# Relational graph network with edge-masked attention and feature normalisation

A Trainium2 kernel in raw Bass, and a series of changes to it. Each change is traced through the code, then its result is given.

Each layer multiplies gathered edge tiles in `grow` by one-hot matrices on the tensor engine, into `ps` banks 6 and 7, and the vector engine adds the products into the group sums `hn`. Between layers, `turn_sums` transposes `hn` into PSUM banks, `take_turned` applies the maximum with zero into `hB`, `make_x` multiplies blocks of `hB` by the weights of three edge types at a time, and `take_made` adds the bias into `xst`, which the sync engine stores to DRAM for the next layer's gathers. Some of this work is done early, inside a layer's turns, and edge counts are accumulated in banks 0 to 4 beside the tiles. After the last layer the nodes are normalised, scored against each other under the edge mask, weighted and normalised again. Semaphore counts such as `s_tn`, `s_feat`, `s_xm`, `s_xe` and `s_add` order the engines on each bank and buffer.

## The inputs

The reference program's inputs, by name, type and shape:

~~~text
x: float32 [3125, 128]
src: int32 [103125]
dst: int32 [103125]
edge_type_9: int32 [103125]
L0_gnn_weights: float32 [3, 9, 128, 128]
L0_gnn_biases: float32 [3, 9, 128]
L1_gnn_beta: float32 [1]
~~~

## The kernel

This version passes the check below. Parts that the changes do not touch are left out, as marked.

~~~python
from contextlib import ExitStack
import concourse.bass as bass
from concourse import mybir
F32 = mybir.dt.float32
BF16 = mybir.dt.bfloat16
F16 = mybir.dt.float16
I32 = mybir.dt.int32
I16 = mybir.dt.int16
ALU = mybir.AluOpType
ACT = mybir.ActivationFunctionType
AX = mybir.AxisListType
P = 128
U = 8
HALF = 4
RB = 102
GR = 62
BODY = 24
PAIRS = 8
SLOTS = 4
BIG = 1.0e30
EPS = 1e-05
X0 = 6
KR = 28
KS = 14
ROW_BIT = 15
DIGIT = 11
ROW = 12
WHOLE = 1023
def gnn_program(nc, x, src, dst, edge_type, weights, biases, beta, out):
    N, D = x.shape
    E = src.shape[0]
    L, R = weights.shape[0], weights.shape[1]
    NB = -(-N // P)
    NP = NB * P
    LAST = N - (NB - 1) * P
    RF = R * D
    ET = -(-E // (P * U)) * U
    FULL = E // ET
    REST = E - FULL * ET
    assert D == P and FULL == P - 1
    MB = -(-N // RB)
    NK = MB + 1
    PAD_ROW = MB * RB
    NT = -(-((E + MB * (P - 1)) // P) // BODY) * BODY
    TURNS = NT // BODY
    KW = NT + BODY
    GT = -(-E // P)
    LAP = MB - 1
    ROUNDS = GT // GR
    assert GT + LAP <= NT and ROUNDS * GR == GT and GR >= LAP + BODY and NT % PAIRS == 0 and PAIRS % SLOTS == 0
    SLOT_SHIFT = 16
    SLOT_MUL = -(-(1 << SLOT_SHIFT) // GR)
    assert GT * SLOT_MUL < 1 << 24 and all(t * SLOT_MUL >> SLOT_SHIFT == t // GR for t in range(GT))
    HN = -(-MB // SLOTS)
    TC = -(-NT // P)
    PW = P + 32
    SLO = [max(0, P * c - 32) for c in range(TC)]
    SHI = [min(GT, P * c + P) for c in range(TC)]
    assert LAP <= 32
    CP = 332
    EP = ET - CP
    HW = NT // 2
    ROW_SHIFT = 19
    ROW_MUL = -(-(1 << ROW_SHIFT) // RB)
    BLOCK_SHIFT = 10
    NINTH_SHIFT = 13
    NINTH_MUL = -(-(1 << NINTH_SHIFT) // R)
    JB = 5
    JOINT_MUL = -(-(1 << BLOCK_SHIFT) // JB)
# ... lines 70 to 72 left out
    assert CP <= REST and EP % KR == 0 and KR % KS == 0 and HW <= 512 and NT <= 1 << DIGIT
    assert BODY % PAIRS == 0 and BODY % U == 0 and U == 2 * SLOTS and ET <= KW and NT % SLOTS == 0
    assert R * NP < 1 << ROW_BIT and RB <= P and ROW_BIT + 7 <= 2 * DIGIT and NB % JB == 0 and PAD_ROW <= NP
    G3 = 3 * D
    XC = RF // G3
    XU = 5
    XB = 3
    XQ = NB * XC
    assert NB % XU == 0 and RF % G3 == 0
    XN = NB // XU
    BANKS = -(-NP // 512)
    assert BANKS == 7
    WIDTH = [min(512, NP - 512 * c) for c in range(BANKS)]
    EARLY = NB // XU - 1
    BLOCKS = [range(XU * k, XU * k + XU) for k in range(EARLY)]
    LATE_BLOCKS = range(XU * EARLY, NB)
    REACH = [P * XU * (k + 1) // RB + 1 if P * XU * (k + 1) % RB else P * XU * (k + 1) // RB for k in range(EARLY)]
    GROUPS = [range(REACH[k - 1] if k else 0, REACH[k]) for k in range(EARLY)]
    CUT = P * XU * EARLY // RB
    LATE_GROUPS, AGAIN_GROUPS = range(CUT, MB), range(0, CUT)
    AGAIN_BLOCKS = range(0, XU * EARLY)
    AT_TURN = [-(-(REACH[k] * NT // MB + BODY) // BODY) for k in range(EARLY)]
    PIECES = [1] * (NB - 1) + [XC]
    PAIR_BANKS, ALL_BANKS = (6, 7), (5, 6, 7)
    EARLY_STORES = [EARLY + PIECES[b] for b in LATE_BLOCKS]
    ALL_STORES = [EARLY + n for n in EARLY_STORES]
    assert AT_TURN[-1] < TURNS and all(a < b for a, b in zip(AT_TURN, AT_TURN[1:]))
    STORE_AT = {}
    for k in range(EARLY):
        for j, b in enumerate(BLOCKS[k]):
            STORE_AT[AT_TURN[k] * BODY + 12 + 2 * j] = b
    assert len(STORE_AT) == len(AGAIN_BLOCKS) and max(STORE_AT) < GT
    CG = NB // JB
    CW = JB * RB
    assert CG <= 8 - XB and CW <= 512 and SLOTS * D <= 512
    CB = 10
    CR = 5
    CTURNS = -(-NT // CB)
    CQ = CTURNS * CB
    QUIET = {TURNS * l + i for l in range(L) for i in (0, TURNS - 1)} - {0}
    CELLS_IN = [n for n in range(L * TURNS) if n not in QUIET]
    assert CTURNS <= len(CELLS_IN) and CELLS_IN[CTURNS - 1] < L * TURNS - 8
    CELLS_IN = {n: k for k, n in enumerate(CELLS_IN[0:CTURNS])}
    LAST_USE = NT - SLOTS
    assert GT + LAP <= LAST_USE
    assert CB % CR == 0 and CQ + CR < KW
    PARTS = [[] for _ in range(BODY)]
    for n in range(CG * CB):
        PARTS[n * BODY // (CG * CB)].append((n // CG, n % CG))
    BL = 3
    SC = BL * P
    CHUNKS = -(-NB // BL)
    SB = [min(BL, NB - BL * c) for c in range(CHUNKS)]
    SR = [min(P, MB * RB - P * (BL * c + n - 1)) for c, n in enumerate(SB)]
    SW = [P * (n - 1) + w for n, w in zip(SB, SR)]
    SK = CHUNKS * NB
    JL = 5
    SLICES = SK // JL
    VW = D + 1
    assert NB % JL == 0 and SC <= 512 and BL * VW <= 512 and SR[-1] >= LAST
    assert all(w == P for w in SR[:-1]) and SB[-1] == 1
    TO_TURN, TO_TOP, TO_SHIFT, LEAD = 2, 3, 5, NB + 7
    TO_PV, TO_OUT = LEAD + 2, LEAD + 4
    RING = 38
    assert RING >= TO_PV + 2
    table = nc.dram_tensor("scattered_edges", (P * NT, 1), I32, kind="Internal").ap()
    xts = [nc.dram_tensor("x_of_type", (R * NP, D), F32, kind="Internal").ap()]
    xts += [nc.dram_tensor(f"x_of_type_in_layer{l}", (R * NP, D), F32, kind="Internal").ap() for l in range(1, L)]
    counts = nc.dram_tensor("edge_counts", (NB, P, NP), F32, kind="Internal").ap()
    absent = nc.dram_tensor("edge_absent", (NB, P, NP), BF16, kind="Internal").ap()
    with ExitStack() as ctx:
        def sb(name, shape, dt=F32):
            return ctx.enter_context(nc.sbuf_tensor(name, shape, dt))
        def sem(name):
            return ctx.enter_context(nc.semaphore(name))
        nodes = sb("nodes", [P, NB, D + 1])
        wsb = sb("wsb", [P, L * R, D])
        bias = sb("bias", [P, L * RF])
        hB = sb("hB", [P, NP])
        ident = sb("ident", [P, P])
        negi = sb("negi", [P, P], BF16)
        diag = sb("diag", [P, 3 * P], BF16)
        zerob = sb("zerob", [P, 512], BF16)
        ones = sb("ones", [P, P])
        iota_w = sb("iota_w", [P, RB])
# ... lines 158 to 165 left out
        ends = sb("ends", [P, MB], I32)
        betab = sb("betab", [P, 1])
        big = sb("big", [P, 1])
        oh = sb("oh", [P, U, P])
# ... lines 170 to 180 left out
        REGION = 26900
        region = sb("region", [P, REGION])
        used = [0]
        def part(words, dt=F32):
            a = region[:, used[0]:used[0] + words]
            used[0] += words
            assert used[0] <= REGION, used[0]
            return a if dt == F32 else a.bitcast(dt)
        HALF_ET = ET // 2
        RAISE = float(1 << 17)
# ... lines 191 to 208 left out
        HALF_TURNS = CTURNS // 2
# ... lines 210 to 219 left out
        best = (pos, rowf[:, 0:ET])
        bias_t, ones_3 = bias[:, 0:RF // 2].bitcast(BF16), bias[:, RF // 2:RF // 2 + P // 2].bitcast(BF16)
        tmps = (blk[:, 0:most], wide[:, 0:most], rowf[:, 0:most], tab[:, 0:most].bitcast(F32))
        srci, dsti, typei = key1[:, 0:ET].bitcast(I32), key2[:, 0:ET].bitcast(I32), b7[:, 0:ET]
# ... lines 224 to 254 left out
        ps = ctx.enter_context(nc.psum_tensor("ps", [P, 8, 512], F32))
# ... lines 256 to 321 left out
        UNITS, CONSTANTS, BIAS_PARTS = 15, 21, 33
        block = ctx.enter_context(nc.Block())
        def values_of(eng, a, k, most, n, least=0):
            return nc.values_load_multi_w_load_instructions(
                a[0:1, bass.ds(k * n, n)], engines=[eng.engine], min_val=least, max_val=most)[1]
        def sums_at(k):
            return nc.values_load_multi_w_load_instructions(
                blkt[0:1, bass.ds(k * SLOTS, SLOTS)], engines=[mybir.EngineType.DVE], min_val=0, max_val=(MB - 1) * D,
                skip_runtime_bounds_check_because="blkt holds D times a group from 0 to MB - 1, made in this program")[1]
        def steps_at(k):
            both = nc.values_load_multi_w_load_instructions(
                steps_of[0:1, k, 0:PAIRS + PAIRS // SLOTS], engines=[mybir.EngineType.PE], min_val=0, max_val=(GR - 1) * D,
                skip_runtime_bounds_check_because="steps_of holds D times a tile's number modulo GR, and tiles due from 1 "
                                                  "to GT, made in this program")[1]
            return both[0:PAIRS], both[PAIRS:]
        def banks_at(k):
            return nc.values_load_multi_w_load_instructions(
                banks_due[k // HALF_TURNS][0:1, k % HALF_TURNS, :], engines=[mybir.EngineType.PE], min_val=0, max_val=CG * MB,
                skip_runtime_bounds_check_because="banks_due holds CG times a group's number from 1 to MB, made in this "
                                                  "program")[1]
        def reg_wait(eng, s, value):
            eng.wait_ge(s, value)
            eng.nop(nofuse=True)
        @block.vector
        def _(dve):
            steps = [0]
            def step(ins, mark=None):
                steps[0] += 1
                ins.then_inc(s_d, 1)
                dve.wait_ge(s_d, steps[0])
                if mark:
                    marks[mark] = steps[0]
# ... lines 354 to 371 left out
            H = 2 * NK
# ... lines 373 to 456 left out
            def halves(n):
                return slice(n * HW, (n + 1) * HW)
# ... lines 459 to 494 left out
            MIDWAY = range(8, 8 + 2 * (13 + TC), 2)
# ... lines 496 to 515 left out
            def load_lanes(l):
                dve.wait_ge(s_ln, 1 + l)
            def one_hot(t):
                ins = nc_.tensor_scalar(oh[:, t % U, 0:RB], iota_r, rowf[:, t % NT:t % NT + 1], None, ALU.is_equal)
                if t % SLOTS == SLOTS - 1:
                    ins.then_inc(s_oh, 1)
            def cell_hots(q):
                nc_.tensor_scalar(cl[:, q % CR, :], lane_h, key1[:, q:q + 1], None, ALU.is_equal)
                nc_.tensor_scalar(cr[:, q % CR, :], lane_h[:, 0:CW], key2[:, q:q + 1], None, ALU.is_equal).then_inc(s_co, 1)
# ... lines 525 to 537 left out
            step(nc_.tensor_scalar(g, g, (1 << ROW_BIT) - 1, None, ALU.bitwise_and))
            step(nc_.tensor_scalar(g, g, float(R * NP - 1), None, ALU.min))
            nc_.tensor_copy(rowf[:, NT:KW], rowf[:, 0:BODY])
            step(nc_.tensor_scalar(v, g, 7, None, ALU.arith_shift_right))
            step(nc_.tensor_scalar(w, g, P - 1, None, ALU.bitwise_and))
# ... lines 543 to 551 left out
            step(nc_.scalar_tensor_tensor(out=key2[:, 0:NT], in0=v, scalar=float(RB), in1=rowf[:, 0:NT],
                                          op0=ALU.mult, op1=ALU.add))
            step(nc_.tensor_scalar(wide[:, 0:NT], rowf[:, 0:NT], 0.0, 10000.0, ALU.min, ALU.mult))
            step(nc_.tensor_tensor(key2[:, 0:NT], key2[:, 0:NT], wide[:, 0:NT], ALU.add))
            step(nc_.tensor_scalar(wide[:, 0:NT], rowf[:, 0:NT], RB - 0.5, 10000.0, ALU.is_gt, ALU.mult))
# ... lines 557 to 565 left out
            def take_tiles(l, i):
                first, cells = NT * l, CELLS_IN.get(TURNS * l + i)
                for u in range(min(BODY, LAST_USE - i * BODY)):
                    n, t = divmod(u, SLOTS)
                    if t == 0:
                        bs = sums_at(i * (BODY // SLOTS) + n)
                        dve.wait_ge(s_used, (first + i * BODY + u) // SLOTS + 1)
                    if i * BODY + u + U < NT:
                        one_hot(first + i * BODY + u + U)
                    for q, c in PARTS[u] if cells is not None else ():
                        if c == 1:
                            dve.wait_ge(s_ct, cells * CB + q + 1)
                            cell_hots(cells * CB + q + CR - 1)
                    dve.wait_ge(s_add, i * BODY + (first + u + 2 * SLOTS))
                    h = hn[0:RB, bass.ds(bs[t], D)]
                    nc_.tensor_tensor(h, h, ps[0:RB, 6 + n % 2, t * D:(t + 1) * D],
                                      ALU.add).then_inc(s_add, 1 if i * BODY + u < LAST_USE - 1 else 1 + NT - LAST_USE)
            turned, made, stored = [0], [0], [0] * XU
            def take_turned(groups, banks, relu=True):
                for j, g in enumerate(range(groups[0], groups[-1] + 1, SLOTS)):
                    lo, hi = g * RB, min(g + SLOTS, groups[-1] + 1) * RB
                    dve.wait_ge(s_tn, turned[0] + 1)
                    summed = ps[:, banks[j % len(banks)], 0:hi - lo]
                    if relu:
                        ins = nc_.tensor_scalar(hB[:, lo:hi], summed, 0.0, None, ALU.max)
                    else:
                        ins = nc_.tensor_copy(hB[:, lo:hi], summed)
                    ins.then_inc(s_feat, 1)
                    turned[0] += 1
            def take_made(l, blocks, banks, clear=False):
                for j, (b, c) in enumerate((b, c) for b in blocks for c in range(XC)):
                    u = b % XU
                    if c == 0:
                        if stored[u]:
                            dve.wait_ge(s_xd[u], 16 * stored[u])
                        stored[u] += PIECES[b]
                    dve.wait_ge(s_xm, made[0] + 1)
                    nc_.tensor_tensor(xst[:, u, c * G3:(c + 1) * G3], ps[:, banks[j % len(banks)], 0:G3],
                                      bias[:, l * RF + c * G3:l * RF + (c + 1) * G3], ALU.add).then_inc(s_xe, 1)
                    made[0] += 1
                    if clear and c == 1:
                        n = b - blocks[0]
                        ins = nc_.memset(hn[0:RB, n * MB * D // len(blocks):(n + 1) * MB * D // len(blocks)], 0.0)
                if clear:
                    step(ins)
            for l in range(L):
                if l:
                    take_turned(LATE_GROUPS, ALL_BANKS)
                    take_made(l, LATE_BLOCKS, ALL_BANKS)
                    for u in range(U):
                        one_hot(NT * l + u)
                    take_turned(AGAIN_GROUPS, ALL_BANKS)
                    take_made(l, AGAIN_BLOCKS, ALL_BANKS, clear=True)
                    load_lanes(l)
                for i in range(0, TURNS):
                    if l < L - 1 and i in AT_TURN:
                        k = AT_TURN.index(i)
                        take_turned(GROUPS[k], PAIR_BANKS)
                        take_made(l + 1, BLOCKS[k], PAIR_BANKS)
                    take_tiles(l, i)
            take_turned(range(MB), ALL_BANKS, relu=False)
            def moments(z, b):
                return nc_.bn_stats(stats[:, b, :], z[:, b, 0:D])
            def gather_moments():
                for b in range(NB):
                    ins = nc_.bn_aggr(mv[:, b, :], stats[:, b, :])
                step(ins)
            T0 = 3
            for b in range(0, NB, 4):
                n = min(4, NB - b)
                dve.wait_ge(s_t, T0 + b // 4 + 1)
                ins = nc_.tensor_tensor(nodes[:, b:b + n, 0:D], nodes[:, b:b + n, 0:D],
                                        ps[:, b // 4, 0:n * P].rearrange("p (b d) -> p b d", b=n), ALU.add)
            step(ins, "added")
            for b in range(NB):
                ins = moments(nodes, b)
# ... lines 642 to 655 left out
            for c in range(BANKS):
                dve.wait_ge(s_ut, c + 1)
                nc_.tensor_scalar(hA[:, 512 * c:512 * c + WIDTH[c]], hB[:, 512 * c:512 * c + WIDTH[c]], betab[:, 0:1],
                                  None, ALU.mult).then_inc(s_bt, 1)
            def keep_max(a):
                c, j = divmod(a, NB)
                w = SW[c]
                dve.wait_ge(s_ev, a + 1)
                best = run[:, c % 2, 0:w]
                if j == 0:
                    nc_.tensor_copy(best, ring[:, a % RING, 0:w]).then_inc(s_mx, 1)
                else:
                    dve.wait_ge(s_mx, a)
                    nc_.tensor_tensor(best, best, ring[:, a % RING, 0:w], ALU.max).then_inc(s_mx, 1)
            def find_top(c):
                n, w = SB[c], SR[c]
                wide_ = P if n > 1 else w
                dve.wait_ge(s_tr, c + 1)
                step(nc_.tensor_reduce(top[0:w, BL * c:BL * c + n],
                                       ps[0:w, 6, 0:n * P].rearrange("p (b m) -> p b m", b=n),
                                       AX.X, ALU.max, negate=True))
                nc_.tensor_tensor(spread[0:w, 0:n * wide_].rearrange("p (b m) -> p b m", b=n),
                                  ident[0:w, 0:wide_].unsqueeze(1).to_broadcast([w, n, wide_]),
                                  top[0:w, BL * c:BL * c + n].unsqueeze(2).to_broadcast([w, n, wide_]),
                                  ALU.mult).then_inc(s_dg, 1)
            def shifted(b):
                c, j = divmod(b, NB)
                if j == 0:
                    dve.wait_ge(s_sh, c + 1)
                s_ = ring[:, b % RING, 0:SW[c]]
                nc_.tensor_tensor(s_, s_, shift[:, c % 2, 0:SW[c]], ALU.add).then_inc(s_bs, 1)
            def weighted(b):
                c, j = divmod(b, NB)
                k = b // JL
                if b % JL == 0:
                    dve.wait_ge(s_cl[k % 3], 16 * (k // 3 + 1))
                dve.wait_ge(s_be, b + 1)
                e = ring[:, b % RING, 0:SW[c]]
                nc_.scalar_tensor_tensor(out=e, in0=e, scalar=1.0, in1=ct[:, k % 3, j % JL, 0:SW[c]],
                                         op0=ALU.min, op1=ALU.mult).then_inc(s_bw, 1)
            outs = [0]
            def sums_of(c):
                return ps[0:SR[c], 4 + c % 2, 0:SB[c] * VW].rearrange("p (t w) -> p t w", w=VW)
            def finish(c, part_):
# ... lines 700 to 718 left out
                elif part_ == 3:
                    for t in range(n):
                        ins = nc_.bn_aggr(mv[0:w, b0 + t, :], stats[0:w, b0 + t, :])
                else:
                    ins = nc_.tensor_scalar(mv[:, 0:b0 + n, 1], mv[:, 0:b0 + n, 1], EPS, None, ALU.add)
                    marks["var2"] = steps[0] + 1
# ... lines 725 to 727 left out
            FULL_C = CHUNKS - 1
            for i in range(SK + LEAD + 1):
# ... lines 730 to 738 left out
                c, o = divmod(i - NB - TO_OUT, NB)
                if 0 <= c < FULL_C and o < (5 if c == FULL_C - 1 else 4):
                    finish(c, o)
            def normed(b, w=P):
                return nc_.tensor_scalar(fin[0:w, b, :], fin[0:w, b, :], mv[0:w, b, 0:1], mv[0:w, b, 1:2],
                                         ALU.subtract, ALU.mult)
            NF = BL * FULL_C
# ... lines 746 to 754 left out
            finish(FULL_C, 2)
            for b in range(8, 10):
                ins = normed(b)
            ins.then_inc(s_res, 1)
            finish(FULL_C, 3)
            dve.wait_ge(s_d, outs[0])
            step(nc_.tensor_scalar(mv[:, NF:NB, 1], mv[:, NF:NB, 1], EPS, None, ALU.add), "var3")
            for b in range(10, NF):
                ins = normed(b)
                if b % XU == XU - 1:
                    ins.then_inc(s_res, 1)
            dve.wait_ge(s_a, 3)
            step(nc_.reciprocal(mv[:, NF:NB, 1], mv[:, NF:NB, 1]))
            normed(NF, SR[FULL_C]).then_inc(s_res, 1)
        @block.sync
        def _(sp):
            sp.wait_ge(s_d, marks["cleared"])
            for a, t in ((src, srci), (dst, dsti), (edge_type, typei)):
                for lo, hi in ((0, 112), (112, FULL)):
                    sp.dma_start(t[lo:hi, :], a[lo * ET:hi * ET].rearrange("(p t) -> p t", t=ET)).then_inc(s_edges, 16)
                sp.dma_start(t[FULL:P, 0:REST], a[FULL * ET:E].rearrange("(p t) -> p t", p=1)).then_inc(s_edges, 16)
            sp.dma_start(bias[:, :], biases.rearrange("l r f -> (l r f)").partition_broadcast(P)).then_inc(s_bias, 16)
            sp.dma_start(nodes[:, 0:NB - 1, 0:D],
                         x[0:(NB - 1) * P, :].rearrange("(b p) d -> p b d", p=P)).then_inc(s_const, 16)
            sp.dma_start(nodes[0:LAST, NB - 1, 0:D], x[(NB - 1) * P:N, :]).then_inc(s_const, 16)
            sp.dma_start(nodes[LAST:P, NB - 1, 0:D], x[0:P - LAST, :]).then_inc(s_const, 16)
            sp.dma_start(wsb[:, :, :], weights.rearrange("l r e f -> e (l r) f")).then_inc(s_const, 16)
            sp.dma_start(betab[:, :], beta.partition_broadcast(P)).then_inc(s_const, 16)
            sp.wait_ge(s_d, marks["filler"])
            cells = table.rearrange("(p t) w -> p (t w)", p=P)
            sp.dma_start(cells, tab[:, 0:NT]).then_inc(s_fill, 16)
            xv = [a.rearrange("(n r) d -> n r d", r=R) for a in xts]
            for q in range(NB * XC):
                b, c = q // XC, q % XC
                sp.wait_ge(s_x0e, q + 1)
                sp.dma_start(xv[0][b * P:(b + 1) * P, 3 * c:3 * c + 3, :],
                             x0[q % X0].rearrange("p (r d) -> p r d", r=3)).then_inc(s_x0d[q % X0], 16)
            sp.wait_ge(s_d, marks["columns"])
            sp.wait_ge(s_scat, 16 * CP)
            sp.dma_start(tab[:, 0:NT], cells).then_inc(s_srt, 16)
            given = [0]
            def store(l, b, cond=None):
                types = R // PIECES[b]
                for lo in range(0, R, types):
                    given[0] += XC // PIECES[b]
                    sp.wait_ge(s_xe, given[0])
                    sp.dma_start(xv[l][b * P:(b + 1) * P, lo:lo + types, :],
                                 xst[:, b % XU, lo * D:(lo + types) * D].rearrange("p (r d) -> p r d", r=types),
                                 cond=cond).then_inc(s_xd[b % XU], 16)
            def pass_on(l):
                for t in range(GT):
                    sp.wait_ge(s_g[t % GR], 16 * (ROUNDS * l + t // GR + 1))
                    sp.sem_inc(s_seq, 1)
                    if l < L - 1 and t in STORE_AT:
                        store(l + 1, STORE_AT[t])
# ... lines 810 to 812 left out
            for l in range(1, L):
                for b in LATE_BLOCKS:
                    store(l, b)
                for b in AGAIN_BLOCKS:
# ... lines 817 to 821 left out
            def load_absent(k):
                if k >= 3:
                    sp.wait_ge(s_pa, JL * (k - 2))
                c, n = divmod(k, NB // JL)
                sp.dma_start(mk[:, k % 3, :, 0:SW[c]],
                             absent[JL * n:JL * n + JL, :, SC * c:SC * c + SW[c]].rearrange("j p m -> p j m"),
                             ).then_inc(s_mk[k % 3], 16)
            def load_counts(k):
                if k >= 3:
                    sp.wait_ge(s_bw, JL * (k - 2))
                c, n = divmod(k, NB // JL)
                sp.dma_start(ct[:, k % 3, :, 0:SW[c]],
                             counts[JL * n:JL * n + JL, :, SC * c:SC * c + SW[c]].rearrange("j p m -> p j m"),
                             ).then_inc(s_cl[k % 3], 16)
            for k in range(3):
                load_absent(k)
            sp.wait_ge(s_d, marks["added"])
            for k in range(3):
                load_counts(k)
# ... lines 841 to 846 left out
            for i in range(XN):
                sp.wait_ge(s_res, i + 1)
                lo, hi = i * XU, min((i + 1) * XU, NB - 1)
                sp.dma_start(out[lo * P:hi * P, :].rearrange("(b p) d -> p b d", p=P),
                             fin[:, lo:hi, :]).then_inc(s_out, 16)
# ... lines 852 to 854 left out
        def _(pool):
# ... lines 856 to 878 left out
            def finished(ins):
                done[0] += 1
                ins.then_inc(s_pool, 1)
                pool.wait_ge(s_pool, done[0])
# ... lines 883 to 893 left out
            assert done[0] == CONSTANTS
            pool.wait_ge(s_bias, 16)
            H3 = 3 * NK
            finished(nc_.tensor_copy(bias_x[0][0:H3, :], bias[0:H3, 0:RF]))
# ... lines 898 to 931 left out
        def _(pe):
# ... lines 933 to 941 left out
            def bucket(lo, n, b, k):
                if b == 0:
                    pe.wait_ge(s_d, marks["bases"])
                if k >= 2:
                    pe.wait_ge(s_bm, k - 1)
                pe.matmul(ps[:, b % 2, 0:n], ltri_up[:, :], eq[:, b, lo:lo + n], start=True, stop=False)
                pe.matmul(ps[:, b % 2, 0:n], choose[0:2 * NK, b, :], base_h[0:2 * NK, lo:lo + n],
                          start=False, stop=True).then_inc(s_bk, 1)
            def turn_nodes(c):
                if c >= 2:
                    pe.wait_ge(s_x0c, c - 1)
                for b in range(4 * c, min(4 * c + 4, NB)):
                    mm = pe.transpose(ps[:, 2 + c % 2, (b % 4) * P:(b % 4 + 1) * P], nodes[:, b, 0:D], ident[:, :])
                mm.then_inc(s_x0t, 1)
            def first_x(q):
# ... lines 957 to 963 left out
                pe.matmul(ps[:, 4 + q % 4, 0:G3], ones_3[0:3 * NK, :], bias_t[0:3 * NK, c * G3:(c + 1) * G3],
                          start=True, stop=False)
                pe.matmul(ps[:, 4 + q % 4, 0:G3], hB[:, b * P:(b + 1) * P],
                          wsb[:, 3 * c:3 * c + 3, :].rearrange("p r d -> p (r d)"),
                          start=False, stop=True).then_inc(s_x0m, 1)
            for b in range(NK):
                bucket(0, CP, b, b)
            pe.wait_ge(s_const, 80)
            pe.wait_ge(s_pool, BIAS_PARTS)
            turn_nodes(0)
# ... lines 974 to 988 left out
            for c in range(TC):
                w = min(P, NT - P * c)
                mm = pe.matmul(ps[0:w, 4, HW + c:HW + c + 1], past_t[0:MB - 1, P * c:P * c + w], shiftcol[0:MB - 1, 0:1],
                               start=True, stop=True)
            mm.then_inc(s_t, 1)
            def turn(source, ready=None):
                for b in range(NB):
                    if ready and b % 4 == 0:
                        ready(b // 4)
                    mm = pe.transpose(ps[:, b // 4, (b % 4) * P:(b % 4 + 1) * P], source(b), ident[:, :])
                    if b % 4 == 3 or b == NB - 1:
                        mm.then_inc(s_t, 1)
            pe.wait_ge(s_bm, 2 * NK)
            for c in range(4):
                pe.matmul(ps[:, c, :], zerob[:, 0:P], zerob[:, :], start=True, stop=False,
                          skip_group_check=True)
            for t in range(EP):
# ... lines 1006 to 1008 left out
                for d in range(2):
                    for n in range(2):
                        mm = pe.matmul(ps[:, 2 * d + n, 0:HW], oh_q[:, k, d, :],
                                       oh_s[:, k, n * HW:(n + 1) * HW], start=False, stop=False,
                                       skip_group_check=True)
                if t % KS == KS - 1:
                    mm.then_inc(s_put, 1)
            for n in range(2):
                pe.matmul(ps[:, 4 + n, :], zerob[:, 0:P], zerob[:, :], start=True, stop=False, skip_group_check=True)
            pe.wait_ge(s_d, marks["words"])
            for c in range(TC):
                w = min(P, NT - P * c)
                mm = pe.transpose(ps[0:w, 6 + c // 4, c % 4 * P:(c % 4 + 1) * P], wide[:, P * c:P * c + w], ident[:, :])
                if c % 4 == 3 or c == TC - 1:
                    mm.then_inc(s_wt, 1)
            for c in range(TC):
                w = min(P, NT - P * c)
                if c % 4 == 0:
                    pe.wait_ge(s_wc, c // 4 + 1)
                for lo, hi in ((SLO[c], min(SHI[c], 512)), (max(SLO[c], 512), SHI[c])):
                    if lo < hi:
                        mm = pe.matmul(ps[:, 4 + lo // 512, lo % 512:lo % 512 + hi - lo], wordt[0:w, P * c:P * c + P],
                                       pick[0:w, c, lo - SLO[c]:hi - SLO[c]], start=False, stop=False,
                                       skip_group_check=True)
            mm.then_inc(s_pt, 1)
            pe.wait_ge(s_d, marks["rows"])
            for c in range(CG):
                pe.matmul(ps[:, c, 0:CW], zerob[:, 0:P], zerob[:, 0:CW], start=True, stop=False,
                          skip_group_check=True)
            pe.matmul(ps[:, 0, 0:RB], diag[:, P:2 * P], diag[:, P:P + RB], start=False, stop=False,
                      skip_group_check=True)
            def use_tiles(l, i):
                first, cells = NT * l, CELLS_IN.get(TURNS * l + i)
                for u in range(min(BODY, LAST_USE - i * BODY)):
                    n, t = divmod(u, SLOTS)
                    if u % PAIRS == 0:
                        at, due = steps_at((i * BODY + u) // PAIRS)
                    if cells is not None and u == 0:
                        ready = banks_at(cells)
                    if t == 0:
                        reg_wait(pe, s_seq, (due[u % PAIRS // SLOTS] & WHOLE) + GT * l)
                        pe.wait_ge(s_oh, i * (BODY // SLOTS) + (first // SLOTS + n + 1))
                        pe.wait_ge(s_add, i * BODY + (first + u + SLOTS))
                    mm = pe.matmul(ps[0:RB, 6 + n % 2, t * D:(t + 1) * D], oh[:, u % U, 0:RB], grow[:, bass.ds(at[u % PAIRS], D)],
                                   start=True, stop=True)
                    if t == SLOTS - 1:
                        mm.then_inc(s_used, 1 if i * BODY + u < LAST_USE - 1 else 1 + (NT - LAST_USE) // SLOTS)
                    for q, c in PARTS[u] if cells is not None else ():
                        k = cells * CB + q
                        if c == 0:
                            pe.wait_ge(s_co, k + 1)
                            reg_wait(pe, s_cz, ready[q] & WHOLE)
                        mm = pe.matmul(ps[:, c, 0:CW], cl[:, q % CR, c * P:(c + 1) * P], cr[:, q % CR, :],
                                       start=False, stop=False, skip_group_check=True)
                        if c == CG - 1:
                            mm.then_inc(s_ct, 1)
            def turn_steps():
                for b in range(CG):
                    mm = pe.transpose(ps[:, 5, RB + b * P // 2:RB + (b + 1) * P // 2].bitcast(BF16),
                                      steps_down[:, b * P:(b + 1) * P].bitcast(BF16), diag[:, P:2 * P])
                mm.then_inc(s_ln, 1)
            turn_steps()
            turned, made = [0], [0]
            def turn_sums(groups, banks, added):
                pe.wait_ge(s_add, added + 2 * SLOTS)
                if made[0]:
                    pe.wait_ge(s_xe, made[0])
                first = turned[0]
                for j, lo in enumerate(range(groups[0], groups[-1] + 1, SLOTS)):
                    if j >= len(banks):
                        pe.wait_ge(s_feat, first + j - len(banks) + 1)
                    for t, b in enumerate(range(lo, min(lo + SLOTS, groups[-1] + 1))):
                        mm = pe.transpose(ps[:, banks[j % len(banks)], t * RB:(t + 1) * RB], hn[0:RB, b * D:(b + 1) * D],
                                          ident[0:RB, 0:RB])
                    mm.then_inc(s_tn, 1)
                    turned[0] += 1
                pe.wait_ge(s_feat, turned[0])
            def make_x(l, blocks, banks):
                first = made[0]
                for j, (b, c) in enumerate((b, c) for b in blocks for c in range(XC)):
                    if j >= len(banks):
                        pe.wait_ge(s_xe, first + j - len(banks) + 1)
                    pe.matmul(ps[:, banks[j % len(banks)], 0:G3], hB[:, b * P:(b + 1) * P],
                              wsb[:, l * R + 3 * c:l * R + 3 * c + 3, :].rearrange("p r d -> p (r d)"),
                              start=True, stop=True).then_inc(s_xm, 1)
                    made[0] += 1
            for l in range(L):
                if l:
                    turn_sums(LATE_GROUPS, ALL_BANKS, NT * l)
                    make_x(l, LATE_BLOCKS, ALL_BANKS)
                    turn_sums(AGAIN_GROUPS, ALL_BANKS, NT * l)
                    make_x(l, AGAIN_BLOCKS, ALL_BANKS)
                    pe.wait_ge(s_xe, made[0])
                    turn_steps()
                for i in range(0, TURNS):
                    if l < L - 1 and i in AT_TURN:
                        k = AT_TURN.index(i)
                        turn_sums(GROUPS[k], PAIR_BANKS, NT * l + i * BODY)
                        make_x(l + 1, BLOCKS[k], PAIR_BANKS)
                        pe.wait_ge(s_xe, made[0])
                    use_tiles(l, i)
            pe.wait_ge(s_cz, CG + CG * MB)
            turn_sums(range(MB), ALL_BANKS, NT * L)
            turn(lambda b: hB[:, b * P:(b + 1) * P])
            pe.wait_ge(s_d, marks["added"])
            turn(lambda b: unit[:, b, :], lambda c: pe.wait_ge(s_un, min(XN, (4 * c + 3) // XU + 1)))
            def scores(a):
                c, j = divmod(a, NB)
                k, w = a // JL, SW[c]
                if c == 0:
                    pe.wait_ge(s_bt, (P * j + P - 1) // 512 + 1)
# ... lines 1120 to 1123 left out
                if a >= 4:
                    pe.wait_ge(s_ev, a - 3)
                pe.matmul(ps[:, a % 4, 0:w], hA[:, j * P:(j + 1) * P], hB[:, SC * c:SC * c + w], start=True, stop=False)
                if a % JL == 0:
                    pe.wait_ge(s_mk[k % 3], 16 * (k // 3 + 1))
                pe.matmul(ps[:, a % 4, 0:w], negi[:, :], mk[:, k % 3, j % JL, 0:w],
                          start=False, stop=True).then_inc(s_pa, 1)
            def turn_max(c):
                w = SR[c]
                pe.wait_ge(s_mx, NB * (c + 1))
                for t in range(SB[c]):
                    mm = pe.transpose(ps[0:w, 6, t * P:(t + 1) * P], run[:, c % 2, t * P:t * P + w], ident[:, :])
                mm.then_inc(s_tr, 1)
            def spread_max(c):
                pe.wait_ge(s_dg, c + 1)
                pe.matmul(ps[:, 7, 0:SW[c]], ones[0:SR[c], :], spread[0:SR[c], 0:SW[c]],
                          start=True, stop=True).then_inc(s_rp, 1)
            def weigh(b):
                c, j = divmod(b, NB)
                w = SR[c]
                if j == 0:
                    if c >= 2:
                        pe.wait_ge(s_oe, c - 1)
                    pe.matmul(ps[0:w, 4 + c % 2, 0:SB[c] * VW], zerob[:, 0:w], zerob[:, 0:SB[c] * VW],
                              start=True, stop=False, skip_group_check=True)
                pe.wait_ge(s_bw, b + 1)
                for t in range(SB[c]):
                    mm = pe.matmul(ps[0:w, 4 + c % 2, t * VW:(t + 1) * VW], ring[:, b % RING, t * P:t * P + w],
                                   nodes[:, j, :], start=False, stop=(j == NB - 1), skip_group_check=True)
                mm.then_inc(s_bv, 1)
            for i in range(SK + TO_PV):
# ... lines 1155 to 1164 left out
        def _(act):
            def copy_turned(c):
                act.wait_ge(s_x0t, c + 1)
                n = min(4, NB - 4 * c)
                act.copy(hB[:, 4 * c * P:(4 * c + n) * P], ps[:, 2 + c % 2, 0:n * P]).then_inc(s_x0c, 1)
            copy_turned(0)
# ... lines 1171 to 1186 left out
            for n in range(2):
                act.wait_ge(s_wt, n + 1)
                m = min(512, NT // P * P - 512 * n)
                ins = act.copy(wordt[:, 512 * n:512 * n + m], ps[:, 6 + n, 0:m])
                if 512 * n + m < NT and n:
# ... lines 1192 to 1194 left out
            def refill(c, b):
                at = {b * RB // P: P + b * RB % P, b * RB // P + 1: b * RB % P}
                own = [j for j in range(c * JB, (c + 1) * JB) if j in at and (at[j] >= P or at[j] > P - RB)]
                runs = [(c * JB, (c + 1) * JB)]
                if own:
                    runs = [(lo, hi) for lo, hi in ((c * JB, own[0]), (own[-1] + 1, (c + 1) * JB)) if lo < hi]
                for lo, hi in runs:
                    ins = act.copy(ps[:, c, (lo - c * JB) * RB:(hi - c * JB) * RB], zerob[:, 0:(hi - lo) * RB])
                for j in own:
                    ins = act.copy(ps[:, c, (j - c * JB) * RB:(j - c * JB + 1) * RB], diag[:, at[j]:at[j] + RB])
                ins.then_inc(s_cz, 1)
            for b in range(MB):
# ... lines 1207 to 1210 left out
                for c in range(CG):
# ... lines 1212 to 1215 left out
                    else:
                        act.sem_inc(s_cz, 1)
                act.activation(mkst, stage, ACT.Relu, bias=big[:, 0:1], scale=-BIG).then_inc(s_cm, 1)
                rows = slice(b * RB, (b + 1) * RB)
                act.wait_ge(s_cm, b + 1)
# ... lines 1221 to 1253 left out
            NF = BL * (CHUNKS - 1)
# ... lines 1255 to 1258 left out
_INS = ['x', 'src', 'dst', 'edge_type_9', 'L0_gnn_weights', 'L0_gnn_biases', 'L1_gnn_beta']
def kernel(**inputs):
# ... lines 1261 to 1266 left out
    for name in _INS:
        a = _np.ascontiguousarray(inputs[name])
        arrays[f"in_{name}_dram"] = a
        args.append(nc.dram_tensor(f"in_{name}_dram", a.shape, _mybir.dt.from_np(a.dtype), kind="ExternalInput").ap())
    n, d = inputs['x'].shape
    args.append(nc.dram_tensor("out_0_dram", (n, d), _mybir.dt.float32, kind="ExternalOutput").ap())
# ... lines 1273 to 1276 left out
~~~

## The check

Each version is built for the chip and then run in the instruction-level simulator with its race detector on. The run must end, and the outputs must be finite and agree with the reference within bounds. A version can fail by a data race (a PSUM bank conflict among them), a semaphore race, a deadlock, NaN or inf, wrong values, a read of memory that it has not written, or a refusal by the build. The simulator fills memory that was never written with NaN and refuses most reads of bytes that still belong to an earlier tile.

## Change 1, to the kernel above

~~~diff
--- before.py
+++ after.py
@@ -114,6 +114,7 @@
     assert CTURNS <= len(CELLS_IN) and CELLS_IN[CTURNS - 1] < L * TURNS - 8
     CELLS_IN = {n: k for k, n in enumerate(CELLS_IN[0:CTURNS])}
     LAST_USE = NT - SLOTS
+    WARM_AT, WARM_LAST, WARM_FROM = 14, 5, TURNS * BODY - 4 * SLOTS - 1
     assert GT + LAP <= LAST_USE
     assert CB % CR == 0 and CQ + CR < KW
     PARTS = [[] for _ in range(BODY)]
@@ -611,7 +612,7 @@
             for l in range(L):
                 if l:
                     take_turned(LATE_GROUPS, ALL_BANKS)
-                    take_made(l, LATE_BLOCKS, ALL_BANKS)
+                    take_made(l, LATE_BLOCKS, (7, 5, 6))
                     for u in range(U):
                         one_hot(NT * l + u)
                     take_turned(AGAIN_GROUPS, ALL_BANKS)
@@ -1053,6 +1054,9 @@
                                    start=True, stop=True)
                     if t == SLOTS - 1:
                         mm.then_inc(s_used, 1 if i * BODY + u < LAST_USE - 1 else 1 + (NT - LAST_USE) // SLOTS)
+                        if i * BODY + u >= WARM_FROM:
+                            for _ in range(WARM_AT if i * BODY + u < LAST_USE - 1 else WARM_LAST):
+                                pe.matmul(ps[:, 5, :], zerob[:, 0:P], zerob[:, :], start=True, stop=True)
                     for q, c in PARTS[u] if cells is not None else ():
                         k = cells * CB + q
                         if c == 0:
@@ -1069,7 +1073,7 @@
                 mm.then_inc(s_ln, 1)
             turn_steps()
             turned, made = [0], [0]
-            def turn_sums(groups, banks, added):
+            def turn_sums(groups, banks, added, all_kept=True):
                 pe.wait_ge(s_add, added + 2 * SLOTS)
                 if made[0]:
                     pe.wait_ge(s_xe, made[0])
@@ -1082,10 +1086,17 @@
                                           ident[0:RB, 0:RB])
                     mm.then_inc(s_tn, 1)
                     turned[0] += 1
-                pe.wait_ge(s_feat, turned[0])
-            def make_x(l, blocks, banks):
+                if all_kept:
+                    pe.wait_ge(s_feat, turned[0])
+            def make_x(l, blocks, banks, groups=None):
                 first = made[0]
                 for j, (b, c) in enumerate((b, c) for b in blocks for c in range(XC)):
+                    if groups and c == 0:
+                        batches = -(-len(groups) // SLOTS)
+                        seen = -(-(P * (b + 1) - groups[0] * RB) // (SLOTS * RB))
+                        pe.wait_ge(s_feat, turned[0] - batches + min(batches, seen))
+                    if groups and j == 2:
+                        pe.wait_ge(s_feat, turned[0])
                     if j >= len(banks):
                         pe.wait_ge(s_xe, first + j - len(banks) + 1)
                     pe.matmul(ps[:, banks[j % len(banks)], 0:G3], hB[:, b * P:(b + 1) * P],
@@ -1094,8 +1105,8 @@
                     made[0] += 1
             for l in range(L):
                 if l:
-                    turn_sums(LATE_GROUPS, ALL_BANKS, NT * l)
-                    make_x(l, LATE_BLOCKS, ALL_BANKS)
+                    turn_sums(LATE_GROUPS, ALL_BANKS, NT * l, all_kept=False)
+                    make_x(l, LATE_BLOCKS, (7, 5, 6), LATE_GROUPS)
                     turn_sums(AGAIN_GROUPS, ALL_BANKS, NT * l)
                     make_x(l, AGAIN_BLOCKS, ALL_BANKS)
                     pe.wait_ge(s_xe, made[0])
~~~

The change adds extra zero matmuls into `ps` bank 5 near each layer's end, moves the late blocks to banks (7, 5, 6), and replaces one `s_feat` wait by waits inside `make_x`. Two things are to be checked: whether those matmuls touch nothing in bank 5 still to be read, and whether each late `make_x` matmul follows the `take_turned` reads of its bank and writes of its `hB` columns.

`WARM_FROM` is NT-17, and the added matmuls run behind tiles NT-17 to NT-5, all in a layer's last turn. Bank 5 then holds the lanes that `turn_steps` wrote for `cell_hots`; nothing else in columns 0 to 407 outlives `turn_sums`, and no printed read in the layers goes past column 421. `QUIET` leaves that turn without cells. `s_add` runs `2 * SLOTS` ahead, so the wait before tile NT-20 demands NT-24 adds, every tile of earlier turns. The Vector queue is strict FIFO (the Trainium skill, PSUM page), so the layer's `cell_hots` are over, and `turn_sums` rewrites bank 5 before its next read.

`LATE_GROUPS`, `range(25, 31)`, makes two batches: bank 5 for `hB` columns 2550 to 2957, bank 6 for 2958 to 3161. Blocks 20 to 22 end at column 2943 and have `seen` = 1; blocks 23 and 24 need both. Index 0 writes bank 7, idle since the waits in `turn_sums`; index 1 writes bank 5, already read; index 2 writes bank 6 after `pe.wait_ge(s_feat, turned[0])`. From index 3 the `s_xe` wait covers the same bank, as `take_made` names (7, 5, 6) too.

Verdict: it passes the check.

Result: the version passed the check.

## Change 2, on top of change 1

~~~diff
--- before.py
+++ after.py
@@ -1054,9 +1054,6 @@
                                    start=True, stop=True)
                     if t == SLOTS - 1:
                         mm.then_inc(s_used, 1 if i * BODY + u < LAST_USE - 1 else 1 + (NT - LAST_USE) // SLOTS)
-                        if i * BODY + u >= WARM_FROM:
-                            for _ in range(WARM_AT if i * BODY + u < LAST_USE - 1 else WARM_LAST):
-                                pe.matmul(ps[:, 5, :], zerob[:, 0:P], zerob[:, :], start=True, stop=True)
                     for q, c in PARTS[u] if cells is not None else ():
                         k = cells * CB + q
                         if c == 0:
~~~

The change removes the extra zero matmuls into `ps` bank 5 from `use_tiles` and leaves the new bank order and `s_feat` waits in place. Two things are to be checked: whether no semaphore count and no later read of bank 5 depends on the removed matmuls, and whether the waits in `make_x` alone order its bank writes and `hB` reads after `take_turned`.

The removed matmuls have no `then_inc` and do not set `mm`, so `s_used` and every other count stay. In the next layer `turn_sums` transposes four groups into columns 0 to 407 of bank 5, and `take_turned` reads those 408; `make_x` writes `0:G3` with `start=True`, `take_made` reads `0:G3`, and `turn_steps` writes the lanes anew for `cell_hots`. After the last layer `turn_sums` and `turn` write before each read, and `weigh` opens its bank with a `start=True` matmul. No read meets the removed zeros.

In layer 1 the early groups give 8 batches, so `turned[0]` is 10 after the late two. Block 20 has `seen` = 1 and waits for `s_feat` at 9: bank 5 is read, and `hB` columns 2550 to 2957 are written, which contain its 2560 to 2687. Index 0 takes bank 7, free since the waits in `turn_sums`; index 1 takes bank 5. Index 2 takes bank 6 after `pe.wait_ge(s_feat, turned[0])`, at 10, when `hB` is complete to column 3161. Later indices wait on `s_xe` for the same bank three indices back.

Verdict: it passes the check.

Result: the version passed the check.

## Change 3, to the kernel above

~~~diff
--- before.py
+++ after.py
@@ -773,13 +773,13 @@
                 for lo, hi in ((0, 112), (112, FULL)):
                     sp.dma_start(t[lo:hi, :], a[lo * ET:hi * ET].rearrange("(p t) -> p t", t=ET)).then_inc(s_edges, 16)
                 sp.dma_start(t[FULL:P, 0:REST], a[FULL * ET:E].rearrange("(p t) -> p t", p=1)).then_inc(s_edges, 16)
-            sp.dma_start(bias[:, :], biases.rearrange("l r f -> (l r f)").partition_broadcast(P)).then_inc(s_bias, 16)
             sp.dma_start(nodes[:, 0:NB - 1, 0:D],
                          x[0:(NB - 1) * P, :].rearrange("(b p) d -> p b d", p=P)).then_inc(s_const, 16)
             sp.dma_start(nodes[0:LAST, NB - 1, 0:D], x[(NB - 1) * P:N, :]).then_inc(s_const, 16)
             sp.dma_start(nodes[LAST:P, NB - 1, 0:D], x[0:P - LAST, :]).then_inc(s_const, 16)
             sp.dma_start(wsb[:, :, :], weights.rearrange("l r e f -> e (l r) f")).then_inc(s_const, 16)
-            sp.dma_start(betab[:, :], beta.partition_broadcast(P)).then_inc(s_const, 16)
+            sp.dma_start(bias[:, :], biases.rearrange("l r f -> (l r f)").partition_broadcast(P)).then_inc(s_bias, 16)
+            sp.dma_start(betab[:, :], beta.partition_broadcast(P)).then_inc(s_bias, 16)
             sp.wait_ge(s_d, marks["filler"])
             cells = table.rearrange("(p t) w -> p (t w)", p=P)
             sp.dma_start(cells, tab[:, 0:NT]).then_inc(s_fill, 16)
~~~

The change issues the `bias` load after the `nodes` and `wsb` loads and makes the `betab` load increment `s_bias` instead of `s_const`. Two things are to be checked: whether the increments left on `s_const` reach every value waited for, such as 80 on the tensor engine, and whether `s_bias` at 16 proves that all of `bias` has landed before the pool engine copies it.

`s_const` is incremented by three `nodes` loads, the `wsb` load and, in the kernel, the `betab` load: 5 × 16 = 80, the value of `pe.wait_ge(s_const, 80)`. Without `betab` the total is 64, so the tensor engine would stop there for good. A deadlock shows only when nothing else can move, and the pool's wait is met before that.

`bias` and `betab` are now issued back to back, each adding 16 to `s_bias`, with no wait between them. The Trainium skill's DMA page says that each engine taking part posts its own +1 after its own data, and that two DMAs in flight on one semaphore fill each other's count. Both destinations have 128 partitions, hence 16 engines: eight engines done with both loads give 8 × 2 = 16 while the other eight still write `bias`.

`pool.wait_ge(s_bias, 16)` can therefore be met with the help of either load. The pool then copies `bias[0:H3, 0:RF]`, 96 partitions, of which some may not have landed.

Verdict: it fails with a semaphore race.

Result: the version failed with a semaphore race.

~~~text
SemaphoreRace: Pool (I-35832) waits for semaphore $103 s_bias >= 16, which can be met by SP (I-30329) (incremented it to 16) and also by SP (I-30330) (incremented it to 32): on hardware the wait may pass after either.
~~~
